# A change to a kernel

A Trainium2 kernel in Tile for eight cores. Each change is traced through the code before it is run; then its result is given, and at the end why.

## The inputs

From the reference program:

~~~python
kernel_name = 'mk_recurrent_d2_jaxref_r8_7eacc9'
~~~

The reference program's inputs, by name, type and shape, before any split over the cores:

~~~text
L0_attn_x: bfloat16 [4, 512, 128]
L0_attn_Wq: bfloat16 [128, 128]
L0_attn_Wk: bfloat16 [128, 128]
L0_attn_Wv: bfloat16 [128, 128]
L0_attn_Wo: bfloat16 [128, 128]
L0_attn_bo: bfloat16 [128]
L0_attn_wk_comp: bfloat16 [16]
L0_attn_wv_comp: bfloat16 [16]
L0_attn_pe: bfloat16 [16, 128]
L0_attn_Wg: bfloat16 [128, 3]
L0_attn_bg: bfloat16 [3]
L0_ffn_W1: bfloat16 [8, 128, 512]
L0_ffn_b1: bfloat16 [8, 512]
L0_ffn_W2: bfloat16 [8, 512, 128]
L0_ffn_b2: bfloat16 [8, 128]
L0_ffn_Wr: bfloat16 [128, 8]
L0_ffn_br: bfloat16 [8]
L1_attn_ln_w: bfloat16 [128]
L1_attn_ln_b: bfloat16 [128]
L1_attn_W_qkv: bfloat16 [128, 384]
L1_attn_b_qkv: bfloat16 [384]
L1_attn_W_proj: bfloat16 [128, 128]
L1_attn_b_proj: bfloat16 [128]
L1_ffn_gate_w: bfloat16 [128, 8]
L1_ffn_gate_b: bfloat16 [8]
L1_ffn_w1: bfloat16 [8, 128, 512]
L1_ffn_b1: bfloat16 [8, 512]
L1_ffn_w2: bfloat16 [8, 512, 128]
L1_ffn_b2: bfloat16 [8, 128]
~~~

## The kernel

This version passes the check below. Parts that the changes do not touch are left out, as marked.

~~~python
import contextlib
import functools
import ml_dtypes
import numpy as np
import concourse.bass as bass
import concourse.tile as tile
from concourse import mybir
from concourse.libnrt import (
    PhysicalAddress,
    get_dma_mask_from_physical,
    logical_to_physical_core_id,
)
F32 = mybir.dt.float32
BF = mybir.dt.bfloat16
U32 = mybir.dt.uint32
AF = mybir.ActivationFunctionType
ALU = mybir.AluOpType
AX = mybir.AxisListType
BIG = 1.0e30
SCALE = float(1.0 / np.sqrt(8.0))
EPS = 1e-5
GROUPS = [list(range(8))]
ACT_SET = 6
def input_shard_spec():
    return {"L0_attn_x": (("core_a", "core_b"), None, None)}
def _bf(a):
    return np.ascontiguousarray(a.astype(ml_dtypes.bfloat16))
@functools.cache
def _tables():
# ... lines 30 to 33 left out
    for half in range(2):
        pos = np.concatenate([(1 - half) * 256 + np.arange(256), half * 256 + np.arange(256)])
        ang = pos[:, None].astype(np.float32) * inv[None, :]
        C, S = np.cos(ang), np.sin(ang)
        cs.append(np.concatenate([C.T[f_of_d], S.T[f_of_d]], axis=1))
        r = np.arange(32)[:, None]
        mk = np.zeros((32, 8, 96), np.float32)
        kk = np.arange(64)[None, :]
        n = np.arange(32)[None, :]
        for j in range(8):
            ok = (kk <= r + 32) & (kk > r)
# ... lines 45 to 49 left out
        mask.append(np.tile(mk.reshape(32, 768), (4, 1)))
        stab.append(half * 256 + 32 * np.arange(8)[None, :] + (d % 32)[:, None])
    ang = np.arange(512)[:, None].astype(np.float32) * inv[None, :]
    trig = np.concatenate([np.cos(ang), np.sin(ang)], axis=1).reshape(4, 128, 8).transpose(1, 0, 2)
    ident = np.eye(128, dtype=np.float32)
# ... lines 55 to 58 left out
    A = np.zeros((128, 4, 112), np.float32)
    for i in range(4):
        for j in range(4):
            A[32 * i + 3 * j + 0, j, 0:64] = 1
            A[32 * i + 3 * j + 1, j, 64:96] = 1
            A[32 * i + 3 * j + 2, j, 96:112] = 1
    c4 = np.arange(4)[None, :]
    hm = (((d % 32) // 8)[:, None] == c4).astype(np.float32)
    em = ((d % 32)[:, None] == (8 * c4 + 8) % 32).astype(np.float32)
    fm = (f_of_d[:, None] == c4).astype(np.float32)
    ind = ((d // 16)[:, None] == np.arange(8)[None, :]).astype(np.float32)
    ind16 = (d[:, None] == (d % 16)[None, :]).astype(np.float32)
    com_a = np.concatenate([ident, ind16, hm, fm, ind, trig.reshape(128, 32)], axis=1)
    com_b = np.concatenate([rep, A.reshape(128, 448)], axis=1)
    cneg = np.tile((-1e-30 * (np.arange(8) + 1))[None, :], (128, 1))
    iota8 = np.tile(np.arange(8)[None, :], (128, 1))
    kk16 = np.tile((np.arange(16) % 8)[None, :], (128, 1))
# ... lines 76 to 78 left out
def _ranks(arm):
    base = arm.logical - arm.logical % 8
    phys = [logical_to_physical_core_id(base + q, arm.node_id_4, trn_type="TRN2") for q in range(8)]
    return arm.logical % 8, phys
def _target(arm, rank):
    me, phys = _ranks(arm)
    pa = PhysicalAddress.from_phys(phys[rank], node_id=arm.node_id_4)
    return dict(
        pid=pa.pnc,
        routing_id=pa.rid,
        dma_engine_mask=get_dma_mask_from_physical(int(arm) % 128, phys[rank]),
    )
def kernel(tc, ins, outs):
    nc = tc.nc
    out = outs[0]
    v, sc, g, te = nc.vector, nc.scalar, nc.gpsimd, nc.tensor
# ... lines 95 to 103 left out
    with sb_cm as sb:
        cnt = [0]
        pools = {}
        def T(shape, dt=BF, name=None):
            cnt[0] += 1
            return sb.tile(list(shape), dt, name=f"{name or 't'}_{cnt[0]}")
        def psum(tag):
            def alloc(shape, dt=F32):
                cnt[0] += 1
                return pools[tag].tile(list(shape), dt, name=f"{tag}_{cnt[0]}", tag=tag)
            return alloc
        PS, PF, ACC = psum("ps"), psum("pf"), psum("acc")
        EP, RP, OX, FB = psum("ep"), psum("rp"), psum("ox"), psum("ff")
        def mm(o, l, r, start, stop, chk=False):
            return te.matmul(o, l, r, start=start, stop=stop, skip_group_check=not chk)
# ... lines 119 to 122 left out
        sc.dma_start(out=com[:], in_=t_com_a[:, :])
# ... lines 124 to 142 left out
        cneg, iota8, kk16 = hf[:, 0:8], hf[:, 8:16], hf[:, 16:32]
        hm32, em32, id8, spos = hf[:, 32:36], hf[:, 36:40], hf[:, 40:48], hf[:, 48:56]
        sc.dma_start(out=W3[:, 256:384], in_=ins["L0_attn_Wv"][:, :])
        W1s, W2s = [], []
        for L in range(2):
            W1s.append(T([128, 8, 512], BF, f"w1_{L}"))
            W2s.append(T([128, 8, 4, 128], BF, f"w2_{L}"))
        def load_w(L, n1, n2):
            for hh in range(2):
                es = slice(4 * hh, 4 * hh + 4)
                nc.sync.dma_start(out=W1s[L][:, es, :], in_=ins[n1][es, :, :].rearrange("e p h -> p e h"))
            for hh in range(2):
                es = slice(4 * hh, 4 * hh + 4)
                nc.sync.dma_start(
                    out=W2s[L][:, es, :, :], in_=ins[n2][es, :, :].rearrange("e (p c) d -> p e c d", c=4)
                )
# ... lines 159 to 161 left out
        v.memset(pe[:], 0.0)
        rowb = T([128, 400], BF, "rowb")
        v.memset(rowb[:], 0.0)
        b1t = T([128, 8, 4], BF, "b1t")
        b1p = T([128, 512], BF, "b1p")
# ... lines 167 to 171 left out
        g.dma_start(out=Wgr[:, 3:11], in_=ins["L0_ffn_Wr"][:, :])
        g.dma_start(out=rowb[0:1, 0:3], in_=ins["L0_attn_bg"][:].unsqueeze(0))
        g.dma_start(out=rowb[0:1, 3:11], in_=ins["L0_ffn_br"][:].unsqueeze(0))
        g.dma_start(out=pe[0:16, :], in_=ins["L0_attn_pe"][:, :])
        g.dma_start(out=b1p[0:8, :], in_=ins["L0_ffn_b1"][:, :])
# ... lines 177 to 189 left out
        g.dma_start(out=b2pad[0:8, :], in_=ins["L0_ffn_b2"][:, :])
        g.dma_start(out=rowb[0:1, 16:144], in_=ins["L0_attn_bo"][:].unsqueeze(0))
        Wo = T([128, 128], BF, "Wo")
        nc.sync.dma_start(out=Wo[:], in_=ins["L0_attn_Wo"][:, :])
        xo = T([128, 2, 128], BF, "xo")
        nc.sync.dma_start(
            out=xo[:],
            in_=x_in[0, bass.ds(half * 256, 256), :].rearrange("(t p) d -> p t d", p=128),
        )
        Wqkv = T([128, 384], BF, "Wqkv")
        nc.sync.dma_start(out=Wqkv[:], in_=ins["L1_attn_W_qkv"][:, :])
        load_w(1, "L1_ffn_w1", "L1_ffn_w2")
        Wp = T([128, 128], BF, "Wp")
        nc.sync.dma_start(out=Wp[:], in_=ins["L1_attn_W_proj"][:, :])
        lnwb = T([128, 2], BF, "lnwb")
        bqk = T([128, 2], BF, "bqk")
        bv = T([1, 128], BF, "bv")
        gw = T([128, 8], BF, "gw")
        gb = T([128, 8], BF, "gb")
# ... lines 209 to 229 left out
        every = nc.dram_tensor("gathered", [1792, 128], BF)
# ... lines 231 to 236 left out
        def rsqrt(var, rows, scale=1.0, bias=EPS, sgn=-0.5, name="rs"):
            l = T([128, rows], F32, name + "l")
            bt = T([128, 1], F32, name + "b")
            v.memset(bt[:], bias)
            sc.activation(l[:], var, AF.Ln, scale=scale, bias=bt[:])
            r = T([128, rows], F32, name)
            sc.activation(r[:], l[:], AF.Exp, scale=sgn)
            return r, l
# ... lines 245 to 249 left out
        Wl = T([128, 384], BF, "Wl")
        bcol = T([128, 2], F32, "bcol")
        bqm = T([128, 4], F32, "bqm")
        x1 = T([128, 2, 128], F32, "x1")
        xnT = T([128, 512], BF, "xnT")
        def l0():
            mv = T([128, 4, 2], F32, "mv")
            xn = T([128, 4, 128], BF, "xn")
            for t in range(4):
                st6 = T([128, 6], F32, "st6")
                v.bn_stats(st6[:], xr[:, t, :])
                v.bn_aggr(mv[:, t, :], st6[:])
            rstd, _ = rsqrt(mv[:, :, 1], 4, name="rstd0")
            v.tensor_scalar(w3sp[:, :, 0], w3p[:, :, 1], -1.0, None, ALU.mult)
            v.tensor_copy(w3sp[:, :, 1], w3p[:, :, 0])
            wcx = PS([128, 2])
            mm(wcx[:], ind16, wkv[:], True, True)
            wblk = T([128, 2, 8], F32, "wblk")
# ... lines 268 to 277 left out
            RT = T([128, 4, 72], BF, "RT")
# ... lines 279 to 283 left out
            )
            xTp = PS([128, 512], BF)
            for t in range(4):
                te.transpose(xTp[:, 128 * t : 128 * t + 128], xn[:, t, :], ident)
            v.tensor_copy(RT[:, :, 64:72], wblk[:, 1, :].unsqueeze(1).to_broadcast([128, 4, 8]))
            Gp = PS([128, 4, 80])
            for t in range(4):
                mm(Gp[:, t, 0:72], xn[:, t, :], RT[:, t, :], True, True)
            Gq = PF([128, 8])
            for t in range(4):
                mm(Gq[:], xn[:, t, :], trig[:, t, :], t == 0, t == 3)
            v.tensor_copy(xnT[:, 256:512], xTp[:, bass.ds(half * 256, 256)])
            v.tensor_copy(xnT[:, 0:256], xTp[:, bass.ds((1 - half) * 256, 256)])
            G = T([128, 8, 4, 8], BF, "G")
            sc.activation(G[:], Gp[:, :, 0:64].rearrange("p t (f b) -> p f t b", f=8), AF.Copy)
            Gqs = T([128, 8], BF, "Gqs")
            sc.activation(Gqs[:], Gq[:], AF.Copy)
            sc.activation(xcs[:, 64:96].rearrange("p (t b) -> p t b", t=4), Gp[:, :, 64:72], AF.Copy)
            qp = PS([128, 2, 256])
            mm(qp[:, 0, :], W3[:, 0:128], xnT[:, 256:512], True, True)
            mm(qp[:, 1, :], W3s[:, 0:128], xnT[:, 256:512], True, True)
            pec = PF([128, 1])
            mm(pec[:], pe[:], wkv[:, 0:1], True, True)
            pecs = T([128, 1], F32, "pecs")
# ... lines 308 to 314 left out
            mm(Uq[:], W3s[:, 0:128], Gqs[:, 4:8], False, True)
            lgp = PF([128, 2, 11])
            for t in range(2):
                mm(lgp[:, t, :], xnT[:, 256 + 128 * t : 384 + 128 * t], Wgr[:], True, False)
                mm(lgp[:, t, :], onerow, rowb[:, 0:11], False, True)
            kp = PS([128, 512])
            mm(kp[:], W3[:, 128:256], xnT[:], True, True)
            kp2 = PS([128, 512])
            mm(kp2[:], W3s[:, 128:256], xnT[:], True, True)
            kps = T([128, 2, 512], BF, "kps")
            sc.activation(kps[:, 0, :], kp[:], AF.Copy)
            sc.activation(kps[:, 1, :], kp2[:], AF.Copy)
            lgs = T([128, 2, 11], F32, "lgs")
            sc.activation(lgs[:], lgp[:], AF.Copy)
            Um = T([128, 4, 32], F32, "Um")
            v.tensor_tensor(Um[:], Up[:], fm.unsqueeze(2).to_broadcast([128, 4, 32]), ALU.mult)
# ... lines 331 to 336 left out
            kcs = T([128, 48], BF, "kcs")
            v.tensor_scalar(kcs[:, 0:32], ckf[:], pecs[:], None, ALU.add)
            qsb = T([128, 1], BF, "qsb")
            v.tensor_copy(qsb[:], qsum[:])
# ... lines 341 to 353 left out
            qT = T([128, 256], BF, "qT")
            v.tensor_tensor(qT[:], q12[:, 0, :], q12[:, 1, :], ALU.add)
            qk_s = T([128, 2, 512], BF, "k12")
            pos = T([128, 2, 8], F32, "pos")
            v.scalar_tensor_tensor(
# ... lines 359 to 362 left out
                ALU.mult,
                ALU.add,
            )
            v.tensor_tensor(qk_s[:, 0, :], kps[:, 0, :], Ct, ALU.mult)
            v.tensor_tensor(qk_s[:, 1, :], kps[:, 1, :], St, ALU.mult)
            kT = T([128, 512], BF, "kT")
            v.tensor_tensor(kT[:], qk_s[:, 0, :], qk_s[:, 1, :], ALU.add)
            kall = T([128, 8, 112], BF, "kall")
            hT = T([128, 8, 4, 256], BF, "hT0")
# ... lines 372 to 377 left out
            for i in range(2):
                idx = g.value_load(ix8[0:1, i : i + 1], min_val=0, max_val=31)
                cols.append((idx * 16 + (1 - half) * 256) % 512)
            g.tensor_scalar(qbd[:, :, 3, :], qv, hm32[:, 3:4], None, ALU.mult)
            for i in range(2):
                g.tensor_copy(
# ... lines 384 to 388 left out
            g.tensor_copy(b1f[:], b1t[:])
            g.dma_start(out=lnwb[:, 0:1], in_=ins["L1_attn_ln_w"][:].unsqueeze(1))
            g.dma_start(out=lnwb[:, 1:2], in_=ins["L1_attn_ln_b"][:].unsqueeze(1))
            g.dma_start(out=bqk[:], in_=ins["L1_attn_b_qkv"][0:256].rearrange("(k p) -> p k", p=128))
            g.dma_start(out=bv[:], in_=ins["L1_attn_b_qkv"][256:384].unsqueeze(0))
            g.dma_start(out=gw[:], in_=ins["L1_ffn_gate_w"][:, :])
            g.dma_start(out=gb[:], in_=ins["L1_ffn_gate_b"][:].partition_broadcast(128))
# ... lines 396 to 398 left out
            g.dma_start(out=b2o[32:40, :], in_=ins["L1_ffn_b2"][:, :])
            g.dma_start(out=rowb[0:1, 144:272], in_=ins["L1_attn_b_proj"][:].unsqueeze(0))
            g.memset(V1[:, :, :, 8:9], 1.0)
            g.memset(negm1[:], 0.0)
            g.memset(wpad[:], 0.0)
            def ups(*chunks, on="A", pool=None):
                for ch in chunks:
                    e, c2 = divmod(ch, 2)
                    hp = (pool or PF)([128, 2, 256])
                    fold = ch < 8
                    for k in range(2):
# ... lines 410 to 420 left out
                    for k in range(2):
# ... lines 422 to 424 left out
                        else:
                            v.tensor_scalar(ho[:, k, :], hp[:, k, :], bias, 0.0, ALU.add, ALU.max)
            sc.activation(kall[:, :, 64:96], kcs[:, 0:32].unsqueeze(1).to_broadcast([128, 8, 32]), AF.Copy)
            ups(0, 1)
            for c in range(1, 3):
                sc.activation(qbd[:, :, c, :], qv, AF.Copy, scale=hm32[:, c : c + 1])
            v.tensor_tensor(
                msk2[:, :, 96:112],
# ... lines 433 to 437 left out
            v.tensor_copy(kall[:, :, 32:64], kT[:, 256:512].rearrange("p (j k) -> p j k", j=8))
            v.tensor_scalar(qbd[:, :, 0, :], qv, hm32[:, 0:1], None, ALU.mult)
            rw32 = T([128, 2, 8], F32, "rw32")
            def down(t, eh, pool, on="D"):
                yp = pool([128, 4, 128])
                for k in range(4):
                    e = 4 * eh + k
                    for c in range(4):
                        mm(
                            yp[:, k, :],
                            hT[:, e, c, 128 * t : 128 * t + 128],
                            w2a[:, e, c, :],
                            c == 0,
                            c == 3,
                        )
                es = slice(4 * eh, 4 * eh + 4)
                if on == "A":
                    for k in range(4):
                        e = 4 * eh + k
                        sc.activation(ys0[:, t, e, :], yp[:, k, :], AF.Copy, scale=rw32[:, t, e : e + 1])
                    return
                v.tensor_tensor(
                    ys0[:, t, es, :],
                    yp[:],
                    rwp[:, t, es].unsqueeze(2).to_broadcast([128, 4, 128]),
                    ALU.mult,
                )
            def vproj0(hh):
                vp = ACC([64, 4, 128])
                for k in range(4):
                    j = 4 * hh + k
                    mm(vp[:, k, :], xnT[:, 224 + 32 * j : 288 + 32 * j], W3[:, 256:384], True, True)
                sc.activation(
                    Vw[:, 4 * hh : 4 * hh + 4, :, 0:8],
                    vp[:].rearrange("p j (h d) -> p j h d", h=16),
                    AF.Copy,
                )
            R4 = [T([128, 4, 4, 7], F32, "R") for _ in range(2)]
            G4 = [slice(32 * i, 32 * i + 32) for i in range(4)]
            rps = {}
            def rows(t):
                rps[t] = [PS([128, 4, 112]) for _ in range(4)]
                for i, P in enumerate(G4):
                    mm(rps[t][i][:], rep[P, :], msk2[P, 4 * t : 4 * t + 4, :], True, False)
# ... lines 482 to 491 left out
            def rmax(t, i):
                v.tensor_reduce(
                    R4[t][:, i, :, :],
                    rps[t][i][:].rearrange("p j (s k) -> p j s k", k=16),
                    AX.X,
                    ALU.max,
                )
            def mneg(t):
                R = R4[t]
                M3 = T([128, 4, 4, 3], F32, "M3")
                v.tensor_reduce(M3[:, :, :, 0:1], R[:, :, :, 0:4], AX.X, ALU.max)
                v.tensor_reduce(M3[:, :, :, 1:2], R[:, :, :, 4:6], AX.X, ALU.max)
                v.tensor_copy(M3[:, :, :, 2:3], R[:, :, :, 6:7])
                v.tensor_scalar(
                    negm0[t][:, :, 0:12],
                    M3[:].rearrange("p i j s -> p i (j s)"),
                    -0.1 * BIG,
                    -1.0,
                    ALU.max,
                    ALU.mult,
                )
            def ntr(t):
                nTp = ACC([128, 128], BF)
                te.transpose(nTp[:], negm0[t][:].rearrange("p i r -> p (i r)"), ident)
                return nTp
            def ncopy(nTp):
                nT = T([128, 128], BF, "nT")
                v.tensor_copy(nT[:], nTp[:])
                return nT
            def l0_sc(t, nT, rws):
                tps = {i: PS([112, 4, 128]) for i in rws}
                for k in range(4):
                    j = 4 * t + k
                    for i in rws:
                        mm(tps[i][:, k, :], Aseg[G4[i], k, :], nT[G4[i], :], k == 0, False)
                    for i in rws:
                        mm(tps[i][:, k, :], msk2[G4[i], j, :], rep[G4[i], :], False, False)
                    for i in rws:
                        mm(
                            tps[i][:, k, :],
                            kall[G4[i], j, :],
                            qbd[G4[i], j].rearrange("p c q -> p (c q)"),
                            False,
                            k == 3,
                        )
                return tps
            PTs0 = [T([112, 4, 4, 4, 32], BF, "PT") for _ in range(2)]
            def l0_exp(t, tps):
                for i in tps:
                    sc.activation(
                        PTs0[t][:, i, :, :, :].rearrange("p c j q -> p j c q"),
                        tps[i][:].rearrange("p j (c q) -> p j c q", c=4),
                        AF.Exp,
                        scale=SCALE,
                    )
            def l0_pv(t, PT):
                ow = ACC([128, 16, 9])
                ocs = PS([128, 16, 18])
                for i in range(4):
                    for c in range(4):
                        h = 4 * i + c
                        for k in range(4):
                            te.matmul(
                                ow[32 * k : 32 * k + 32, h, :],
                                PT[0:64, i, c, k, :],
                                Vw[:, 4 * t + k, h, :],
                                start=True,
                                stop=True,
                                skip_group_check=True,
                                tile_position=(0, 32 * k),
                            )
                for i in range(4):
                    for c in range(4):
                        h = 4 * i + c
                        te.matmul(
                            ocs[:, h, :],
                            PT[64:112, i, c, :, :].rearrange("p k q -> p (k q)"),
                            Vcs[64:112, h, :],
                            start=True,
                            stop=True,
                            skip_group_check=True,
                            tile_position=(64, 0),
                        )
                return ow, ocs
            oT = T([128, 256], BF, "oT")
            def l0_norm(t, ow, ocs):
                den = T([128, 3, 16], F32, "den")
                ocv = ocs[:].rearrange("p h (s k) -> p s h k", s=2)
                v.tensor_scalar(den[:, 0:2, :], ocv[:, :, :, 8], 1e-30, None, ALU.max)
                v.tensor_scalar(den[:, 2, :], ow[:, :, 8], 1e-30, None, ALU.max)
                v.reciprocal(den[:], den[:])
                v.tensor_tensor(
                    den[:], den[:], gat[:, t, :].unsqueeze(2).to_broadcast([128, 3, 16]), ALU.mult
                )
                o3 = T([128, 3, 16, 8], BF, "o3")
                v.tensor_tensor(
                    o3[:, 0:2],
                    ocv[:, :, :, 0:8],
                    den[:, 0:2].unsqueeze(3).to_broadcast([128, 2, 16, 8]),
                    ALU.mult,
                )
                v.tensor_tensor(
                    o3[:, 2], ow[:, :, 0:8], den[:, 2].unsqueeze(2).to_broadcast([128, 16, 8]), ALU.mult
                )
                return o3
            def l0_add(o3):
                o01 = T([128, 128], BF, "o01")
                fl = o3[:].rearrange("p s h d -> p s (h d)")
                v.tensor_tensor(o01[:], fl[:, 0], fl[:, 1], ALU.add)
                v.tensor_tensor(o01[:], o01[:], fl[:, 2], ALU.add)
                return o01
            def l0_tr(t, o01):
                oTp = PS([128, 128], BF)
                te.transpose(oTp[:], o01[:], ident)
                v.tensor_copy(oT[:, 128 * t : 128 * t + 128], oTp[:])
            def l0_proj(t):
                s0 = PS([128, 128])
                mm(s0[:], onerow, rowb[:, 16:144], True, False)
                mm(s0[:], oT[:, 128 * t : 128 * t + 128], Wo[:], False, True)
                return s0
            ups(2, pool=ACC)
            sr = T([128, 2, 8], F32, "sr")
            v.tensor_tensor(sr[:], lgs[:, :, 3:11], cneg.unsqueeze(1).to_broadcast([128, 2, 8]), ALU.max)
            glg = T([128, 2, 3], F32, "glg")
            v.tensor_copy(glg[:], lgs[:, :, 0:3])
            m8 = T([128, 2, 8], F32, "m8")
            for t in range(2):
                v.max(m8[:, t, :], sr[:, t, :])
            gmx = T([128, 2], F32, "gmx")
            v.reduce_max(gmx[:], glg[:], axis=AX.X)
            rd = T([128, 2, 8], F32, "rd")
            v.tensor_tensor(rd[:], sr[:], m8[:, :, 0:1].to_broadcast([128, 2, 8]), ALU.subtract)
            v.tensor_tensor(glg[:], glg[:], gmx[:].unsqueeze(2).to_broadcast([128, 2, 3]), ALU.subtract)
            rmask = T([128, 2, 8], F32, "rmask")
            v.tensor_tensor(rmask[:], sr[:], m8[:, :, 1:2].to_broadcast([128, 2, 8]), ALU.is_ge)
            rows(0)
            for i in range(4):
                rmax(0, i)
            rex = T([128, 2, 8], F32, "rex")
            sc.activation(rex[:], rd[:], AF.Exp)
            gex = T([128, 2, 3], F32, "gex")
            sc.activation(gex[:], glg[:], AF.Exp)
            vcp = ACC([128, 128])
            mm(vcp[:], xcs[:], W3[:, 256:384], True, False)
            mm(vcp[:], wvp[:], pe[:], False, True)
            sc.activation(Vcs[64:96, :, 0:8], vcp[64:96, :].rearrange("p (h d) -> p h d", h=16), AF.Copy)
            sc.activation(Vcs[96:112, :, 9:17], vcp[96:112, :].rearrange("p (h d) -> p h d", h=16), AF.Copy)
            vproj0(0)
            vproj0(1)
            ups(3, 4, 5)
            mneg(0)
            v.tensor_tensor(rex[:], rex[:], rmask[:], ALU.mult)
            gsm = T([128, 2], F32, "gsm")
            v.reduce_sum(gsm[:], gex[:], axis=AX.X)
            rows(1)
            nTp0 = ntr(0)
            rmax(1, 0)
            nT0 = ncopy(nTp0)
            for i in range(1, 4):
                rmax(1, i)
            ups(6, 7, 8, 9)
            mneg(1)
            rsum = T([128, 2], F32, "rsum")
            v.reduce_sum(rsum[:], rex[:], axis=AX.X)
            v.reciprocal(gsm[:], gsm[:])
            v.reciprocal(rsum[:], rsum[:])
            gat = T([128, 2, 3], F32, "gat")
            v.tensor_tensor(gat[:], gex[:], gsm[:].unsqueeze(2).to_broadcast([128, 2, 3]), ALU.mult)
            v.tensor_tensor(
                rwp[:, :, 0:8], rex[:], rsum[:].unsqueeze(2).to_broadcast([128, 2, 8]), ALU.mult
            )
            v.tensor_tensor(rw32[:], rex[:], rsum[:].unsqueeze(2).to_broadcast([128, 2, 8]), ALU.mult)
            down(0, 0, ACC)
            nTp1 = ntr(1)
            ups(10)
            ups(11, on="D")
            l0_exp(0, l0_sc(0, nT0, range(4)))
            nT1 = ncopy(nTp1)
            rwTp = ACC([128, 256], BF)
            for t in range(2):
                te.transpose(rwTp[:, 128 * t : 128 * t + 128], rwp[:, t, :], ident)
            rwT = T([128, 256], BF, "rwT")
            v.tensor_copy(rwT[:], rwTp[:])
            ups(12, 13, on="D")
            keep = ACC([128, 512])
            for _ in range(2):
                mm(keep[:], ident, xnT[:], True, True)
            l0_exp(1, l0_sc(1, nT1, (0, 1)))
            ups(14, on="D")
            mm(keep[:], ident, xnT[:], True, True)
            l0_exp(1, l0_sc(1, nT1, (2, 3)))
            ups(15, on="D")
            oo0 = l0_pv(0, PTs0[0])
            o3_0 = l0_norm(0, *oo0)
            down(1, 0, PF, "A")
            o01_0 = l0_add(o3_0)
            down(0, 1, PF, "A")
            bp = PS([128, 132])
            for k in range(2):
                mm(bp[:, k : k + 1], Wqkv[:, 128 * k : 128 * k + 128], lnwb[:, 1:2], True, True)
            mm(bp[0:1, 4:132], lnwb[:, 1:2], Wqkv[:, 256:384], True, True)
            v.tensor_tensor(bcol[:], bp[:, 0:2], bqk[:], ALU.add)
            v.tensor_scalar(bqm[:], hm32, bcol[:, 0:1], None, ALU.mult)
            v.tensor_tensor(rowb[0:1, 272:400], bp[0:1, 4:132], bv[:], ALU.add)
            oo1 = l0_pv(1, PTs0[1])
            o3_1 = l0_norm(1, *oo1)
            down(1, 1, PF, "A")
            l0_tr(0, o01_0)
            o01_1 = l0_add(o3_1)
            lnw32 = T([128, 1], F32, "lnw32")
            g.tensor_copy(lnw32[:], lnwb[:, 0:1])
            g.tensor_scalar(Wl[:], Wqkv[:], lnw32[:], None, ALU.mult)
            y0 = [ACC([128, 128]) for _ in range(2)]
            def y0_terms(t, e0):
                for e in range(e0, e0 + 4):
                    mm(y0[t][:], ident, ys0[:, t, e, :], False, e == 7)
            e1 = T([128, 2, 128], F32, "g0e")
            yc = T([128, 2, 128], F32, "g0y")
            pr = T([128, 2, 128], F32, "g0p")
            def clampy(t):
                v.tensor_scalar(yc[:, t, :], y0[t][:], -40.0, None, ALU.max)
            def sg(t, k):
                e = e1[:, t, :]
                if k == 0:
                    sc.activation(e, yc[:, t, :], AF.Exp, scale=-1.0)
                elif k == 1:
                    sc.activation(e, e, AF.Ln, bias=1.0)
                else:
                    sc.activation(e, e, AF.Exp, scale=-1.0)
            for t in range(2):
                mm(y0[t][:], rwT[:, 128 * t : 128 * t + 128], b2pad[:], True, False)
            y0_terms(0, 0)
            y0_terms(0, 4)
            y0_terms(1, 0)
            s0_0 = l0_proj(0)
            clampy(0)
            sg(0, 0)
            l0_tr(1, o01_1)
            y0_terms(1, 4)
            s0_1 = l0_proj(1)
            ysb = T([128, 2, 128], F32, "g0s")
            clampy(1)
            sg(0, 1)
            sg(1, 0)
            sg(0, 2)
            sg(1, 1)
            sg(1, 2)
            for t, s0 in ((0, s0_0), (1, s0_1)):
                v.tensor_copy(ysb[:, t, :], y0[t][:])
                v.tensor_tensor(pr[:, t, :], ysb[:, t, :], s0[:], ALU.mult)
            for t in range(2):
                v.tensor_tensor(pr[:, t, :], pr[:, t, :], e1[:, t, :], ALU.mult)
                v.tensor_tensor(x1[:, t, :], pr[:, t, :], xo[:, t, :], ALU.add)
        def l1():
            mv1 = T([128, 2, 2], F32, "mv1")
            for t in range(2):
                st6 = T([128, 6], F32, "st6b")
                v.bn_stats(st6[:], x1[:, t, :])
                v.bn_aggr(mv1[:, t, :], st6[:])
            rs, lrs = rsqrt(mv1[:, :, 1], 2, scale=1.0 + EPS, bias=EPS * EPS, name="rs1")
            rstd1, _ = rsqrt(mv1[:, :, 1], 2, name="rstd1")
            irs = T([128, 2], F32, "irs")
            sc.activation(irs[:], lrs[:], AF.Exp, scale=0.5)
            ir2 = T([128, 2], F32, "ir2")
            zn = T([128, 2, 128], BF, "zn")
            z = T([128, 2, 128], F32, "z")
            for t in range(2):
                v.tensor_scalar(zn[:, t, :], x1[:, t, :], mv1[:, t, 0:1], rs[:, t : t + 1], ALU.subtract, ALU.mult)
            v.tensor_tensor(ir2[:], irs[:], rstd1[:], ALU.mult)
            zTp = RP([128, 256], BF)
            for t in range(2):
                te.transpose(zTp[:, 128 * t : 128 * t + 128], zn[:, t, :], ident)
            zT = T([128, 256], BF, "zT")
            v.tensor_copy(zT[:], zTp[:])
            for t in range(2):
                g.tensor_scalar(z[:, t, :], x1[:, t, :], mv1[:, t, 0:1], rstd1[:, t : t + 1], ALU.subtract, ALU.mult)
            for arm in tc.SwitchCoreId([mybir.EngineType.Pool], n=256):
                me, _ = _ranks(arm)
                cc.remote_dma(zoth[:], zT[:], remote_sem=cc.sems[0], **_target(arm, me ^ 1))
                cc.wait_inc(cc.sems[0], 16, acquire=[zoth[:]])
            lp = RP([128, 2, 8])
            for t in range(2):
                mm(lp[:, t, :], zT[:, 128 * t : 128 * t + 128], gw[:], True, True)
            qp1 = FB([128, 256])
            mm(qp1[:], Wl[:, 0:128], zT[:], True, True)
            qb1 = T([128, 4, 256], BF, "qb1")
            def qmask(c):
                sc.activation(
                    qb1[:, c, :], qp1[:], AF.Identity, bias=bqm[:, c : c + 1], scale=hm32[:, c : c + 1]
                )
            k1 = T([128, 512], BF, "k1")
            k1x = T([128, 4, 512], BF, "k1x")
            def kproj(src, o):
                kp_ = (RP if o else EP)([128, 256])
                mm(kp_[:], Wl[:, 128:256], src, True, True)
                sc.activation(k1[:, 256 * o : 256 * o + 256], kp_[:], AF.Identity, bias=bcol[:, 1:2])
                ks = slice(256 * o, 256 * o + 256)
                for c in range(4):
                    g.tensor_scalar(
                        k1x[:, c, ks], k1[:, ks], hm32[:, c : c + 1], em32[:, c : c + 1], ALU.mult, ALU.add
                    )
            def vproj(src, o):
                vp_ = EP([128, 2, 128])
                for t in range(2):
                    mm(vp_[:, t, :], src[:, 128 * t : 128 * t + 128], Wl[:, 256:384], True, False)
                    mm(vp_[:, t, :], onerow, rowb[:, 272:400], False, True)
                return vp_
            def vproj_ev(vp_, o):
                sc.activation(
                    V1[:, 2 * o : 2 * o + 2, :, 0:8], vp_[:].rearrange("p t (h d) -> p t h d", h=16), AF.Copy
                )
            lg = T([128, 2, 8], F32, "lg")
            for t in range(2):
                v.scalar_tensor_tensor(lg[:, t, :], lp[:, t, :], ir2[:, t : t + 1], gb[:], ALU.mult, ALU.add)
            n8 = T([128, 2, 8], F32, "n8")
            i8 = T([128, 2, 8], U32, "i8")
            for t in range(2):
                v.max(n8[:, t, :], lg[:, t, :])
                v.max_index(i8[:, t, :], n8[:, t, :], lg[:, t, :])
            ld = T([128, 2, 8], F32, "ld")
            v.tensor_tensor(ld[:], lg[:], n8[:, :, 0:1].to_broadcast([128, 2, 8]), ALU.subtract)
            qmask(0)
            kproj(zT[:], 0)
            lex = T([128, 2, 8], F32, "lex")
            sc.activation(lex[:], ld[:], AF.Exp)
            d2 = T([128, 2], F32, "d2")
            v.tensor_tensor(d2[:], n8[:, :, 1], n8[:, :, 0], ALU.subtract)
            p2 = T([128, 2], F32, "p2")
            sc.activation(p2[:], d2[:], AF.Exp)
            lsum = T([128, 2], F32, "lsum")
            v.reduce_sum(lsum[:], lex[:], axis=AX.X)
            v.reciprocal(lsum[:], lsum[:])
            i2f = T([128, 2, 2], F32, "i2f")
            v.tensor_copy(i2f[:], i8[:, :, 0:2])
            dif = T([128, 2], F32, "dif")
            v.scalar_tensor_tensor(dif[:], p2[:], 0.0, i2f[:, :, 1], ALU.is_gt, ALU.mult)
            v.tensor_tensor(dif[:], dif[:], i2f[:, :, 0], ALU.max)
            v.tensor_tensor(lsum[:], lsum[:], ir2[:], ALU.mult)
            oh = wpad[:, :, 32:40]
            v.tensor_tensor(
                oh,
                iota8.unsqueeze(1).to_broadcast([128, 2, 8]),
                dif[:].unsqueeze(2).to_broadcast([128, 2, 8]),
                ALU.is_equal,
            )
            v.tensor_tensor(lex[:], lex[:], lsum[:].unsqueeze(2).to_broadcast([128, 2, 8]), ALU.mult)
            v.tensor_tensor(wpad[:, :, 0:8], lex[:], oh, ALU.mult)
            vproj_ev(vproj(zT[:], 0), 0)
            ox = OX([128, 512])
            for _ in range(4):
                mm(ox[:], ident, xnT[:], True, True)
            qmask(1)
            qmask(2)
            kproj(zoth[:], 1)
            vp1 = vproj(zoth[:], 1)
            wTp = RP([128, 256], BF)
            for t in range(2):
                te.transpose(wTp[:, 128 * t : 128 * t + 128], wpad[:, t, :], ident)
            wT = T([128, 256], BF, "wT")
            sc.activation(wT[:], wTp[:], AF.Copy)
            v.tensor_scalar(qb1[:, 3, :], qp1[:], hm32[:, 3:4], bqm[:, 3:4], ALU.mult, ALU.add)
            trq = ox[:, 288:416]
            os_ = [ox[:, 144 * t : 144 * t + 144].rearrange("p (h k) -> p h k", h=16) for t in range(2)]
            res = T([128, 2, 128], BF, "res")
            w1, w2 = W1s[1], W2s[1]
            w1v1 = w1[:].rearrange("p e (q c) -> p e q c", c=4)
            b1ov = b1o[:].rearrange("p (q c) -> p q c", c=4)
            hT1 = T([128, 4, 256], BF, "hT1")
            ys = T([128, 2, 8, 128], BF, "ys")
            us = [(t, c) for t in range(2) for c in range(4)]
            rps, qxs, PTs1, hps, ysr = {}, {}, {}, {}, {}
            def R(u, i):
                t, c = us[u]
                P = slice(32 * i, 32 * i + 32)
                rps[u, i] = RP([128, 512])[:]
                mm(rps[u, i], qb1[P, c, 128 * t : 128 * t + 128], k1[P, :], True, True)
            def r(u, i):
                t, c = us[u]
                row = (8 * c + 8) % 32
                with nc.allow_low_precision(reason="softmax shift"):
                    v.tensor_reduce(negm1[:, t, c, i, row : row + 1], rps[u, i], AX.X, ALU.max, negate=True)
            def TR(u):
                t, c = us[u]
                mm(trq, negm1[:, t, c].rearrange("p i r -> p (i r)"), ident, True, True)
            def QX(u):
                t, c = us[u]
                qx = T([128, 128], BF, "qx")
                v.tensor_tensor(qx[:], trq, qb1[:, c, 128 * t : 128 * t + 128], ALU.add)
                qxs[u] = qx
            def E(u, k):
                t, c = us[u]
                if k == 0:
                    PTs1[u] = T([128, 4, 4, 128], BF, "PT1")
                PT, qx = PTs1[u], qxs[u]
                for i in (2 * k, 2 * k + 1):
                    tp = EP([128, 512])
                    P = slice(32 * i, 32 * i + 32)
                    for kt in range(4):
                        ks = slice(128 * kt, 128 * kt + 128)
                        mm(tp[:, ks], k1x[P, c, ks], qx[P, :], kt == 0, kt == 3)
                    sc.activation(
                        PT[:, i, :, :], tp[:].rearrange("p (a q) -> p a q", a=4), AF.Exp, scale=SCALE
                    )
            def V(u, i0=0, i1=4):
                t, c = us[u]
                for i in range(i0, i1):
                    h = 4 * i + c
                    for kt in range(4):
                        mm(os_[t][:, h, :], PTs1[u][:, i, kt, :], V1[:, kt, h, :], kt == 0, kt == 3)
            def up(n):
                c2, k, part = n // 4, (n // 2) % 2, n % 2
                c = 2 * c2 + k
                if n % 4 == 0:
                    hps[0] = FB([128, 2, 256])
                hp = hps[0]
                for e in range(4 * part, 4 * part + 4):
                    mm(hp[:, k, :], w1v1[:, e, :, c], xe1[:, e, :], e == 0 and k == 0, False)
                if part:
                    mm(hp[:, k, :], b1ov[:, :, c], wT[:], False, True)
                if n % 4 == 3:
                    sc.activation(hT1[:, 2 * c2 : 2 * c2 + 2, :], hp[:], AF.Relu)
            def down(n):
                t, e, part = (n // 2) % 2, 4 * (n // 4), n % 2
                if part == 0:
                    ysr[0] = FB([128, 4, 128])
                yp = ysr[0]
                for c in range(2 * part, 2 * part + 2):
                    mm(yp[:], hT1[:, c, 128 * t : 128 * t + 128], w2[:, e : e + 4, c, :], c == 0, c == 3)
                if part:
                    yr = T([128, 4, 128], BF, "ysr")
                    sc.activation(yr[:], yp[:], AF.Copy)
                    g.tensor_tensor(
                        ys[:, t, e : e + 4, :],
                        yr[:],
                        oh[:, t, e : e + 4].unsqueeze(2).to_broadcast([128, 4, 128]),
                        ALU.mult,
                    )
                    if n < 6:
                        g.tensor_tensor(
                            ys[:, t, e : e + 2, :], ys[:, t, e : e + 2, :], ys[:, t, e + 2 : e + 4, :], ALU.add
                        )
                        g.tensor_tensor(ys[:, t, e, :], ys[:, t, e, :], ys[:, t, e + 1, :], ALU.add)
            def ysum(y1, part):
                if part == 0:
                    for t in range(2):
                        mm(y1[:, t, :], wT[:, 128 * t : 128 * t + 128], b2o[:], t == 0, False)
                    terms = [(0, 0), (1, 0), (0, 4)]
                else:
                    terms = [(1, e) for e in range(4, 8)]
                for t, e in terms:
                    mm(y1[:, t, :], ident, ys[:, t, e, :], False, e == (4, 7)[t])
            def out_norm(t):
                o = os_[t]
                rc = T([128, 16], F32, "rc")
                v.reciprocal(rc[:], o[:, :, 8])
                on = T([128, 128], BF, "on")
                v.tensor_tensor(
                    on[:].rearrange("p (h d) -> p h d", h=16),
                    o[:, :, 0:8],
                    rc[:].unsqueeze(2).to_broadcast([128, 16, 8]),
                    ALU.mult,
                )
                return on
            def out_tr(on):
                oTp = RP([128, 128], BF)
                te.transpose(oTp[:], on[:], ident)
                oT1 = T([128, 128], BF, "oT1")
                v.tensor_copy(oT1[:], oTp[:])
                return oT1
            def out_bias():
                sp = RP([128, 128])
                mm(sp[:], onerow, rowb[:, 144:272], True, False)
                return sp
            def out_proj(sp, oT1):
                mm(sp[:], oT1[:], Wp[:], False, True)
            def send():
                for arm in tc.SwitchCoreId([mybir.EngineType.Pool], n=256):
                    me, phys = _ranks(arm)
                    if me != 0:
                        dst = every[256 * (me - 1) : 256 * me, :].rearrange("(t p) d -> p t d", p=128)
                        cc.remote_dma(dst, res[:], remote_sem=cc.sems[1], **_target(arm, 0))
                    else:
                        n_in = sum(
                            get_dma_mask_from_physical(phys[q], phys[0]).bit_count() for q in range(1, 8)
                        )
                        cc.wait_inc(cc.sems[1], n_in, acquire=[every[:, :]])
            xe1 = T([128, 8, 256], BF, "xe1")
            wb = T([128, 8, 256], BF, "wb")
            def bcast(e0, n, bp_):
                for k in range(n):
                    e = e0 + k
                    mm(bp_[:, k, :], ident[:, e : e + 1].to_broadcast([128, 128]), wT[:], True, True)
                sc.activation(wb[:, e0 : e0 + n, :], bp_, AF.Copy)
            def xmul(e, n, eng):
                eng.tensor_tensor(
                    xe1[:, e : e + n, :],
                    wb[:, e : e + n, :],
                    zT[:].unsqueeze(1).to_broadcast([128, n, 256]),
                    ALU.mult,
                )
# ... lines 992 to 1007 left out
            xmul(2, 2, g)
            e1 = T([128, 2, 128], F32, "g1e")
            yc = T([128, 2, 128], F32, "g1y")
            g1 = T([128, 2, 128], F32, "g1g")
            ups = [functools.partial(up, n) for n in range(8)]
            dns = [functools.partial(down, n) for n in range(8)]
            none = lambda: None
            F = {
                2: (ups[2], ups[3], none),
# ... lines 1017 to 1075 left out
            w0 = T([128, 128], F32, "w0")
            v.tensor_tensor(w0[:], z[:, 0, :], sp0[:], ALU.add)
            V(6)
            sp1 = out_bias()
            ysum(y1, 1)
            v.tensor_scalar(yc[:], y1[:], -40.0, None, ALU.max)
            v.tensor_tensor(w0[:], w0[:], y1[:, 0, :], ALU.mult)
            sc.activation(e1[:], yc[:], AF.Exp, scale=-1.0)
            sc.activation(e1[:], e1[:], AF.Ln, bias=1.0)
            sc.activation(e1[:], e1[:], AF.Exp, scale=-1.0)
            V(7)
            on1 = out_norm(1)
            out_proj(sp1, out_tr(on1))
            v.tensor_tensor(g1[:, 1, :], e1[:, 1, :], y1[:, 1, :], ALU.mult)
            g.tensor_tensor(w0[:], w0[:], e1[:, 0, :], ALU.mult)
            g.tensor_tensor(res[:, 0, :], w0[:], x1[:, 0, :], ALU.add)
            s1 = T([128, 128], F32, "s1")
            v.tensor_tensor(s1[:], z[:, 1, :], sp1[:], ALU.add)
            v.tensor_tensor(s1[:], s1[:], g1[:, 1, :], ALU.mult)
            v.tensor_tensor(res[:, 1, :], s1[:], x1[:, 1, :], ALU.add)
            send()
            return res
        E3 = {mybir.EngineType.PE, mybir.EngineType.Activation, mybir.EngineType.DVE}
        def scoped(spec, body, engines):
            with contextlib.ExitStack() as st:
                for tag, bufs in spec:
                    pools[tag] = st.enter_context(tc.psum_pool(name=tag, bufs=bufs))
                with tc.manual_schedule(engines=engines):
                    return body()
        scoped((("ps", 4), ("pf", 2), ("acc", 2)), l0, E3 | {mybir.EngineType.Pool})
        res = scoped((("ep", 3), ("rp", 3), ("ox", 1), ("ff", 1)), l1, E3)
        cc_cm.__exit__(None, None, None)
        of = out[:, :, :].rearrange("b s d -> (b s) d")
        with tc.If(pid == 0):
            nc.sync.dma_start(out=of[256:2048, :], in_=every[:, :])
        sc.dma_start(out=of[0:256, :].rearrange("(t p) d -> p t d", p=128), in_=res[:])
~~~

## The check

Each version is built for the chip and then run in the instruction-level simulator with its race detector on. The run must end, and the outputs must be finite and agree with the reference within bounds. A version can fail by a data race, a semaphore race, a deadlock, NaN or inf, wrong values, a read of memory that it has not written, or a refusal by the build. The simulator fills memory that was never written with NaN and refuses most reads of bytes that still belong to an earlier tile. Tile gives a tile its slot at its first write; tiles of one tag take their slots in the order in which the code first writes them, while other ready work may be reordered; a deadlock over slots is found when the kernel is built.

## Change 1, to the kernel above

~~~diff
--- before.py
+++ after.py
@@ -686,18 +686,13 @@
             down(1, 0, PF, "A")
             o01_0 = l0_add(o3_0)
             down(0, 1, PF, "A")
-            bp = PS([128, 132])
-            for k in range(2):
-                mm(bp[:, k : k + 1], Wqkv[:, 128 * k : 128 * k + 128], lnwb[:, 1:2], True, True)
-            mm(bp[0:1, 4:132], lnwb[:, 1:2], Wqkv[:, 256:384], True, True)
-            v.tensor_tensor(bcol[:], bp[:, 0:2], bqk[:], ALU.add)
-            v.tensor_scalar(bqm[:], hm32, bcol[:, 0:1], None, ALU.mult)
-            v.tensor_tensor(rowb[0:1, 272:400], bp[0:1, 4:132], bv[:], ALU.add)
             oo1 = l0_pv(1, PTs0[1])
             o3_1 = l0_norm(1, *oo1)
             down(1, 1, PF, "A")
             l0_tr(0, o01_0)
-            o01_1 = l0_add(o3_1)
+            o01_1 = T([128, 128], BF, "o01")
+            o3f = o3_1[:].rearrange("p s h d -> p s (h d)")
+            v.tensor_tensor(o01_1[:], o3f[:, 0], o3f[:, 1], ALU.add)
             lnw32 = T([128, 1], F32, "lnw32")
             g.tensor_copy(lnw32[:], lnwb[:, 0:1])
             g.tensor_scalar(Wl[:], Wqkv[:], lnw32[:], None, ALU.mult)
@@ -718,36 +713,54 @@
                     sc.activation(e, e, AF.Ln, bias=1.0)
                 else:
                     sc.activation(e, e, AF.Exp, scale=-1.0)
-            for t in range(2):
+            def y0_bias(t):
                 mm(y0[t][:], rwT[:, 128 * t : 128 * t + 128], b2pad[:], True, False)
+            y0_bias(0)
             y0_terms(0, 0)
             y0_terms(0, 4)
-            y0_terms(1, 0)
-            s0_0 = l0_proj(0)
             clampy(0)
             sg(0, 0)
+            v.tensor_tensor(o01_1[:], o01_1[:], o3f[:, 2], ALU.add)
+            s0_0 = l0_proj(0)
+            y0_bias(1)
+            y0_terms(1, 0)
             l0_tr(1, o01_1)
             y0_terms(1, 4)
             s0_1 = l0_proj(1)
+            bp = PF([128, 132])
+            for k in range(2):
+                mm(bp[:, k : k + 1], Wqkv[:, 128 * k : 128 * k + 128], lnwb[:, 1:2], True, True)
+            mm(bp[0:1, 4:132], lnwb[:, 1:2], Wqkv[:, 256:384], True, True)
             ysb = T([128, 2, 128], F32, "g0s")
+            sg(0, 1)
+            v.tensor_copy(ysb[:, 0, :], y0[0][:])
             clampy(1)
-            sg(0, 1)
+            sg(0, 2)
             sg(1, 0)
-            sg(0, 2)
+            v.tensor_tensor(pr[:, 0, :], ysb[:, 0, :], s0_0[:], ALU.mult)
             sg(1, 1)
+            v.tensor_copy(ysb[:, 1, :], y0[1][:])
+            v.tensor_tensor(pr[:, 0, :], pr[:, 0, :], e1[:, 0, :], ALU.mult)
             sg(1, 2)
-            for t, s0 in ((0, s0_0), (1, s0_1)):
-                v.tensor_copy(ysb[:, t, :], y0[t][:])
-                v.tensor_tensor(pr[:, t, :], ysb[:, t, :], s0[:], ALU.mult)
-            for t in range(2):
-                v.tensor_tensor(pr[:, t, :], pr[:, t, :], e1[:, t, :], ALU.mult)
-                v.tensor_tensor(x1[:, t, :], pr[:, t, :], xo[:, t, :], ALU.add)
+            v.tensor_tensor(pr[:, 1, :], ysb[:, 1, :], s0_1[:], ALU.mult)
+            v.tensor_tensor(x1[:, 0, :], pr[:, 0, :], xo[:, 0, :], ALU.add)
+            v.tensor_tensor(pr[:, 1, :], pr[:, 1, :], e1[:, 1, :], ALU.mult)
+            pr0.append(pr)
+            bps = T([128, 132], F32, "bps")
+            sc.activation(bps[:, 0:2], bp[:, 0:2], AF.Copy)
+            sc.activation(bps[0:1, 4:132], bp[0:1, 4:132], AF.Copy)
+            g.tensor_tensor(bcol[:], bps[:, 0:2], bqk[:], ALU.add)
+            g.tensor_scalar(bqm[:], hm32, bcol[:, 0:1], None, ALU.mult)
+            g.tensor_tensor(rowb[0:1, 272:400], bps[0:1, 4:132], bv[:], ALU.add)
+        pr0 = []
         def l1():
             mv1 = T([128, 2, 2], F32, "mv1")
-            for t in range(2):
-                st6 = T([128, 6], F32, "st6b")
-                v.bn_stats(st6[:], x1[:, t, :])
-                v.bn_aggr(mv1[:, t, :], st6[:])
+            st6 = [T([128, 6], F32, "st6b") for _ in range(2)]
+            v.bn_stats(st6[0][:], x1[:, 0, :])
+            v.tensor_tensor(x1[:, 1, :], pr0[0][:, 1, :], xo[:, 1, :], ALU.add)
+            v.bn_aggr(mv1[:, 0, :], st6[0][:])
+            v.bn_stats(st6[1][:], x1[:, 1, :])
+            v.bn_aggr(mv1[:, 1, :], st6[1][:])
             rs, lrs = rsqrt(mv1[:, :, 1], 2, scale=1.0 + EPS, bias=EPS * EPS, name="rs1")
             rstd1, _ = rsqrt(mv1[:, :, 1], 2, name="rstd1")
             irs = T([128, 2], F32, "irs")
~~~

### Trace

1. The hunks, in order.
   - Hunk 1a removes the `bp = PS([128, 132])` block: three matmuls, and DVE writes of `bcol`, `bqm` and `rowb[0:1, 272:400]`.
   - Hunk 1b opens `l0_add(o3_1)`: tile `o01_1`, view `o3f`, first add in place.
   - Hunk 2a makes `y0_bias(t)` a function, with t=1 issued later; `s0_0` and the second `o01_1` add move behind `sg(0, 0)`.
   - Hunk 2b allocates `bp` from PF after `s0_1`.
   - Hunk 2c interleaves `ysb`, `pr`, `clampy` and `sg`; `x1[:, 1, :]` is no longer written in `l0`, and `pr0.append(pr)` is added.
   - Hunk 2d adds `bps`, two ACT copies, and three Pool ops for `bcol`, `bqm`, `rowb`.
   - Hunk 3 gives `l1` two `st6` tiles and writes `x1[:, 1, :]` between the statistics.

2. PS slots (4). After the `l0_sc` tiles, the first writes are now `ocs` of t=0, `ocs` of t=1, `oTp` of `l0_tr(0)`, `s0_0`, `oTp` of `l0_tr(1)`, `s0_1`. With four slots, `s0_0` takes the slot that an earlier score tile or `ocs` frees, `oTp`(1) follows the first `ocs`, and `s0_1` the second. Does any of these need a release that lies behind it? The `ocs` tiles are released by the `l0_norm(0)` and `l0_norm(1)` multiplies, both issued on DVE before `clampy(0)`. `s0_0` and `s0_1` stay live to the `pr` multiplies, and no later PS tile is requested. No wait points backwards.

3. PF slots (2). The last PF tiles are `down(1, 0)`, `down(0, 1)`, `down(1, 1)`, then `bp`. `bp` takes the slot of `down(0, 1)`, freed by its four `sc.activation(ys0[...])`, which precede every `sg` on ACT. `bp` is 132 × 4 = 528 bytes, within one 2 KiB bank. Its reader `sc.activation(bps[:, 0:2], ...)` comes after `sg(1, 2)`, and no further PF tile waits for it.

4. ACC slots (2). The order is `ow`(0), `ow`(1), `y0[0]`, `y0[1]`; `y0[0]` is first written in `y0_bias(0)` and `y0[1]` in `y0_bias(1)`, so the order of first writes is unchanged. Does the later bias break accumulation? For t=1 PE issues `y0_bias(1)` with start True, then `y0_terms(1, 0)`, `l0_tr(1)`, `y0_terms(1, 4)`. The transpose goes to a PS tile in another bank, so nothing clears the bits of `y0[1]`; the bias is still first and `e == 7` last. For t=0 the sequence bias, 0..3, 4..7 is whole before `clampy(0)` reads it.

5. Could the in-order queues form a cycle?
   - PE: bias 0, terms 0, proj 0, bias 1, terms (1, 0..3), transpose of `o01_1`, terms (1, 4..7), proj 1, `bp`.
   - DVE: `oT` copy 0, first add, `clampy(0)`, second add, `oT` copy 1, `ysb` 0, `clampy(1)`, `pr` 0 by s0, `ysb` 1, `pr` 0 by `e1`, `pr` 1 by s0, `x1` 0, `pr` 1 by `e1`.
   - ACT: the `down` scalings, `sg(0,0)`, `sg(0,1)`, `sg(0,2)`, `sg(1,0)`, `sg(1,1)`, `sg(1,2)`, the two copies.
   - `clampy(0)` needs PE up to terms 0, which need the ACT scalings. The PE transpose needs the second add, which needs `clampy(0)`; PE has by then issued terms 0 without waiting for `o01_1`. `clampy(1)` needs terms (1, 4..7), which stand behind the transpose, itself behind the second add. ACT waits on `clampy(1)` only from `sg(1,0)`, and DVE's `e1` multiply of t=0 needs `sg(0,2)`, which is ahead of it. Every edge goes forward.

6. `o01_1` arithmetic. The old helper adds slices 0 and 1 to bf16, then adds slice 2 in place. The new lines do the same with `o3f[:, 0]`, `o3f[:, 1]`, then `o3f[:, 2]`. `l0_tr(1, o01_1)` is written after the second add, so it reads the three-term sum. Same rounding, same order.

7. The gate values. For t=0: `ysb` copy, times `s0_0`, times `e1[:, 0]` after `sg(0, 2)`, plus `xo`. For t=1: copy, times `s0_1`, times `e1[:, 1]` after `sg(1, 2)` in trace order. A dependency tracker sees each writer before its reader in the text. Each DVE multiply by `s0` has that one PSUM operand, with `ysb` in SBUF, so the Trainium skill's limit on PSUM for VectorE (one tensor input) is met.

8. `x1[:, 1, :]` across scopes. `pr0 = []` is bound in `kernel` before `scoped(..., l0, ...)` runs, so the closure finds it; `l0` appends once and `l1` reads `pr0[0]`. `pr` comes from `sb`, whose context encloses both scopes, not from a PSUM pool that closes with `l0`. The write precedes `v.bn_stats(st6[1][:], x1[:, 1, :])`, the `zn` subtraction and the Pool `z` reads. `st6[0]` and `st6[1]` get different names from `cnt`. Were any earlier reader left without the row? The printed `l0` reads `x1` nowhere.

9. New Pool operands. The Trainium skill's PSUM page says GpSimd cannot touch PSUM. The three new `g` lines read `bps`, `bqk`, `hm32`, `bcol` and `bv`, all SBUF; ACT is what reads `bp`. `bps` has columns 2:4 unwritten, and columns 4:132 on partitions 1..127 unwritten; the Pool reads are exactly `[:, 0:2]` and `[0:1, 4:132]`, both copied. The matmuls write exactly those regions of `bp`; each start clears bits, not data, so columns 0 and 1 survive.

10. Pool after Pool: `bcol` is written and read by the next instruction as a pointer scalar. Each partition's value lies in the same core's 16 partitions, so the cross-core hazard does not arise, and the tracker handles the read-after-write besides. `g.tensor_tensor` mixes fp32 `bps` with bf16 `bqk`; the arithmetic is fp32 and the output fp32 or bf16. The skill names no dtype rule here that this breaks, and whether the builder adds one cannot be seen.

11. Consumers of the moved values: `bqm` in `qmask` and `qb1[:, 3, :]`, `bcol[:, 1:2]` in `kproj`, and `rowb[:, 272:400]` in `vproj` all lie in `l1`, behind the new writers in trace order. Before them, `l0_proj` reads only `rowb[:, 16:144]`. The other rows of `rowb` hold the zero from `v.memset(rowb[:], 0.0)`. `bp` reads raw `Wqkv`, and `Wl` is a separate tile.

12. Space grows by the 528 bytes per partition of `bps`, padded to 544; the total cannot be formed from the printed lines. The parts left out of `_tables`, `rows` and `ups` are not altered.

13. Weighing. No cycle, stale read, missing writer or illegal PSUM access has been found. The riskiest new access is the `l1` read of `pr0[0][:, 1, :]`, closed by `pr0.append(pr)` after the last `pr` multiply, with `pr` in the outer `sb` pool. Next comes the Pool path for `bcol`, closed by the two ACT copies into `bps`. The version is expected to pass, with the mixed-dtype Pool add as the residual doubt.

Verdict before the run: it passes the check (chance of passing: 89 in 100).

### Result

The version passed the check.

## Why change 1 passed

A near version read memory that it had not written, or went out of bounds:

~~~text
concourse.bass_interp.WorkerFailure: Worker process crashed during simulation: 1 (exit code 1), 2 (exit code 1), 3 (exit code 1), 4 (exit code 1), 5 (exit code 1), 6 (exit code 1), 7 (exit code 1), 8 (exit code 1)
Worker 1 raised RuntimeError: Attempt to read data for psum tensor pf_180_1021 (id: 66) accessed memory that's potentially conflicting with
- pf_163_846 (line 113, id: 56)
(The other workers' errors are in this exception's `raised`, and on stderr.)
~~~

From that version to this one:

~~~diff
--- before.py
+++ after.py
@@ -748,5 +748,6 @@
             pr0.append(pr)
             bps = T([128, 132], F32, "bps")
-            sc.activation(bps[:], bp[:], AF.Copy)
+            sc.activation(bps[:, 0:2], bp[:, 0:2], AF.Copy)
+            sc.activation(bps[0:1, 4:132], bp[0:1, 4:132], AF.Copy)
             g.tensor_tensor(bcol[:], bps[:, 0:2], bqk[:], ALU.add)
             g.tensor_scalar(bqm[:], hm32, bcol[:, 0:1], None, ALU.mult)
~~~

The tightest place is the path that takes `bp` out of PSUM. `bp = PF([128, 132])` reuses a slot, and its three matmuls write only `bp[:, 0:2]` and `bp[0:1, 4:132]`. Columns 2:4, and columns 4:132 on partitions 1 to 127, keep what the slot held before.

The passing lines copy exactly the two written regions, `sc.activation(bps[:, 0:2], ...)` and `sc.activation(bps[0:1, 4:132], ...)`. The Pool adds read those same regions of `bps`.

The near version had `sc.activation(bps[:], bp[:], AF.Copy)`, and the simulator refused the read of `pf_180_1021` over `pf_163_846`. Counting the printed allocations back from `bp`, the tile of `down(0, 1)` is the 17th. So 163 is that `[128, 4, 128]` tile, which filled a whole 2 KiB bank, and its bytes were what the wide copy met.

The rule, that the simulator refuses most reads of bytes that still belong to an earlier tile, comes from the check's description and the message. On a chip the stale values would land only in parts of `bps` that nothing printed reads (not run).

The rest holds too. ACT drains PSUM, since the Trainium skill gives GpSimd no access to PSUM, and `x1[:, 1, :]` is written before `v.bn_stats(st6[1][:], x1[:, 1, :])`.

The trace in hindsight. The outcome and its main reason were right. Step 9 decided it: it set the unwritten parts of `bp` and `bps` against the exact ranges that ACT copies and Pool reads. Step 3's slot for `bp`, that of `down(0, 1)`, agrees with the allocation count in the near message.

Step 1 is false in a label, "Hunk 3 gives": the printed diff has two hunks, and the `l1` lines belong to the second. The other counts hold: 132 × 4 = 528 bytes, four PS slots, two PF slots.

Step 10's open doubt over the Pool add of fp32 `bps` with bf16 `bqk` is settled for the build and simulator only. Step 12 could not form the space total from the printed lines; the build accepted it.

To carry over. When an evacuation of a partly written PSUM tile is moved or split between engines, compare the copied range with the regions the matmuls write, because the reused slot still holds an earlier tile's bytes elsewhere.
